# A change to a kernel

A Trainium2 kernel in raw Bass. Each change is traced through the code before it is run; then its result is given, and at the end why.

## The inputs

From the reference program:

~~~python
kernel_name = 'mk_xattn_ffn_d1_seqx_r4_8eb517'
~~~

The reference program's inputs, by name, type and shape:

~~~text
x: float32 [16, 256, 256]
ctx_1024: float32 [16, 256, 256]
L0_xattn_Wq1: float32 [256, 512]
L0_xattn_Wk1: float32 [256, 512]
L0_xattn_Wv1: float32 [256, 512]
L0_xattn_Wk2: float32 [256, 512]
L0_xattn_Wv2: float32 [256, 512]
L0_xattn_Wo: float32 [512, 256]
L0_xattn_bo: float32 [256]
L0_ffn_shared_w1: float32 [512, 256]
L0_ffn_shared_w2: float32 [256, 512]
L0_ffn_expert_w1: float32 [8, 512, 256]
L0_ffn_expert_w2: float32 [8, 256, 512]
L0_ffn_router_w: float32 [8, 256]
L0_ffn_ln_gamma: float32 [256]
L0_ffn_ln_beta: float32 [256]
~~~

## The kernel

This version passes the check below. Parts that the changes do not touch are left out, as marked.

~~~python
from contextlib import ExitStack
import concourse.bass as bass
from concourse import mybir
F32 = mybir.dt.float32
F16 = mybir.dt.float16
F32R = mybir.dt.float32r
I32 = mybir.dt.int32
U32 = mybir.dt.uint32
ALU = mybir.AluOpType
ACT = mybir.ActivationFunctionType
AX = mybir.AxisListType
P = 128
B, T, D = 16, 256, 256
HEADS, DH = 8, 64
INNER = HEADS * DH
KEYS = 2 * T
DC = D // P
IC = INNER // P
TB = T // P
KB = KEYS // P
UNITS = TB * HEADS
E, FW = 8, 512
FC = FW // P
EPS = 1e-5
QSCALE = DH ** -0.5
HSCALE = 16.0
RSCALE = 64.0
# ... lines 28 to 40 stand in the diff
FRONT = 12
K_JOBS = (K0, K1, K2, K3)
# ... lines 43 to 54 left out
LOAD_XB, RS_H, NORM_H, HI_H, LO_H, TURN_H = 8, 23, 25, 25, 26, 25
UP_AT = (30, 33)
# ... lines 57 to 63 stand in the diff
TURN_LAST, ROUTE_AT = 26, 30
WEIGHTS_AT = {-14: 0, -13: 1, -11: 2, -7: 3, -5: 4, 2: 5}
ROUTER_W, SHARED_ROW = range(2)
# ... lines 67 to 76 stand in the diff
        def bank(name):
            return ctx.enter_context(nc.psum_tensor(name, [P, 512], F32))
        def sem(name):
            return ctx.enter_context(nc.semaphore(name))
# ... lines 81 to 87 left out
        w_split = sb("w_split", [P, 2, 5, DC, INNER], F16)
        w_hi, w_lo = w_split[:, 0], w_split[:, 1]
# ... lines 90 to 96 left out
        shared_row = sb("shared_row", [P, D], F32)
# ... lines 98 to 113 left out
        q_st = sb("q_st", [P, 2, 2, IC, T], F16)
# ... lines 115 to 121 left out
        under = sb("under", [P, 1024], F16)
# ... lines 123 to 133 left out
        st2 = sb("st2", [P, TB, 6], F32)
        mv2 = sb("mv2", [P, TB, 2], F32)
# ... lines 136 to 143 stand in the diff
        seen = [sb(f"seen{i}", [P, TB, E], F16) for i in range(2)]
        place = sb("place", [P, TB, E], F32)
# ... lines 146 to 148 left out
        dest = sb("dest", [P, TB], F32)
        dest_at = sb("dest_at", [P, TILES], U32)
        expert_down = sb("expert_down", [P, E], F32)
        token_id = sb("token_id", [P, TILES], I32)
        th = sb("th", [P, 2, T], F32)
        gate = [sb(f"gate{i}", [P, 2, T], F32) for i in range(2)]
        g_hi = sb("g_hi", [P, FC, T], F16)
        g_lo = sb("g_lo", [P, FC, T], F16)
# ... lines 157 to 162 left out
        TBK = bank("TBK")
        const_ready = sem("const_ready")
# ... lines 165 to 221 left out
        h_lo_ready = sem("h_lo_ready")
# ... lines 223 to 231 left out
        prob_ready = sem("prob_ready")
        seen_ready = sem("seen_ready")
        placed = sem("placed")
        rank_read = sem("rank_read")
# ... lines 236 to 243 stand in the diff
        tiles_ready = sem("tiles_ready")
        absent_ready = sem("absent_ready")
# ... lines 246 to 251 left out
        r_ready = sem("r_ready")
# ... lines 253 to 259 left out
        row_in = [sem(f"row_in{i}") for i in range(RING)]
# ... lines 261 to 265 left out
        e_th = sem("e_th")
        e_g = sem("e_g")
# ... lines 268 to 273 stand in the diff
        def matrix_of(f):
            return {1: 0, 2: 2}.get(f, f + 1)
        def extra(n, at):
            return EXTRA_AT.get(n - at)
# ... lines 278 to 284 left out
        def due(n, at):
            i, rest = divmod(n - at, UNITS)
            return i if rest == 0 and 0 <= i < B else None
        def tiles(eng, step):
            def lookup(held):
                def expert(k, c, back):
                    if c - back not in held:
                        held[c - back] = eng.value_load(tile_ei[0:1, bass.ds(k - back, 1)], min_val=0, max_val=E - 1)
# ... lines 293 to 295 left out
            for k in range(-2, SLOTS + 3):
                step(k, k % RING, k // RING, lambda back, k=k: first(k, k, back))
        def tile_in_range(a):
            return not isinstance(a, int) or 0 <= a < SLOTS
        def is_static(b):
            return isinstance(b, int)
        def split_product(o, pairs):
            terms = [t for (lh, ll, rh, rl) in pairs for t in ((lh, rh), (lh, rl), (ll, rh))]
            for n, (l, r) in enumerate(terms):
                mm = nc.tensor.matmul(o, l, r, start=(n == 0), stop=(n == len(terms) - 1))
# ... lines 306 to 312 stand in the diff
        raw_down = w_raw[:, :].rearrange("p (c f) -> p c f", c=DC)
        fb2 = [a[:, :].rearrange("p (c t) -> p c t", c=2) for a in FB]
        fb_heads = [a[:, :].rearrange("p (h d) -> p h d", h=HEADS) for a in FB]
        last_columns = FB[0][:, :].rearrange("p (i c t) -> p i c t", i=TB, c=DC)
        tb2 = TBK[:, :].rearrange("p (c t) -> p c t", c=2)
# ... lines 318 to 320 left out
        diag = row[0][:, 0, 0:2 * P].rearrange("p (c t) -> p c t", c=DC)
# ... lines 322 to 335 left out
        last_tile = piece(1)
# ... lines 337 to 343 stand in the diff
        iota_expert = x_in[:, 1, 32:32 + E]
        iota_room = x_in[:, 1, 64:64 + E]
        iota_p = x_in[:, 1, 96:97]
        ones32 = x_in[:, 1, 128:128 + TILES]
# ... lines 348 to 354 stand in the diff
        e_up = [x1[:, 0:2, :].rearrange("p a b -> p (a b)"), x2[0][:, 0:2, :].rearrange("p a b -> p (a b)")]
# ... lines 356 to 360 left out
        e_res = [a[:, i * D:(i + 1) * D] for a, k in ((w_raw, 4), (above[:, :].bitcast(F32), 2), (under[:, :].bitcast(F32), 2))
                 for i in range(k)]
        def h16(t):
            return row[t % 2][:, :, 0:D].bitcast(F16)
        @block.sync
        def _(sp):
# ... lines 367 to 374 left out
            sp.dma_start(gamma_row[:, :], gamma.rearrange("(a n) -> a n", a=1).broadcast_to([P, D])).then_inc(gamma_in, 16)
            sp.dma_start(beta_row[:, :], beta.rearrange("(a n) -> a n", a=1).broadcast_to([P, D])).then_inc(beta_in, 16)
# ... lines 377 to 396 left out
            def turn_rows(t):
                sp.wait_ge(h_lo_ready, t + 1)
# ... lines 399 to 403 left out
            for n in range(FIRST, LAST):
                f = due(n, LOAD_C)
                if f is not None and f > 0:
# ... lines 407 to 409 left out
                if f is not None and f > 0:
# ... lines 411 to 413 left out
                if f is not None and f > 0:
# ... lines 415 to 418 left out
                if t is not None and t > 0:
                    sp.wait_ge(x2_ready, t * 2)
# ... lines 421 to 430 stand in the diff
                if extra(n, EXTRA_TURN):
                    turn_ternary(*extra(n, EXTRA_TURN))
                f = due(n, TURN_W)
                if f is not None and f > 0:
# ... lines 435 to 441 stand in the diff
                    sp.wait_ge(e_up_full, a - HT_RING + 1)
                sp.dma_start(e_ht[a % HT_RING], g_rows[a % RING][:, 0:D].bitcast(F16), transpose=True)\
                    .then_inc(e_ht_in[a % HT_RING], 16)
            sp.wait_ge(zeroed, 1)
# ... lines 446 to 454 stand in the diff
                if a == 0:
                    for first in range(LEAD):
# ... lines 457 to 462 stand in the diff
        @block.gpsimd
        def _(pool):
            g = nc.gpsimd
            g.memset(ident[:, :], 0.0).then_inc(const_ready, 1)
            g.memset(ident16[:, :], 0.0).then_inc(const_ready, 1)
            g.memset(below16[:, :], 1.0).then_inc(const_ready, 1)
            g.memset(ones[:, :], 1.0).then_inc(const_ready, 1)
            g.memset(ones16[:, :], 1.0).then_inc(const_ready, 1)
# ... lines 471 to 483 stand in the diff
            g.affine_select(out=below16[:, :], in_=below16[:, :], compare_op=ALU.is_gt, fill=0.0, base=0,
                            pattern=[[1, P]], channel_multiplier=-1).then_inc(const_ready, 1)
            def number_lines():
# ... lines 487 to 490 left out
                g.iota(room_tiles, [[ROOM, E], [P, TILES]], base=0, channel_multiplier=0,
# ... lines 492 to 496 left out
                g.iota(iota_room, [[ROOM, E]], base=0, channel_multiplier=0,
# ... lines 498 to 505 left out
            def row_scale(n, e, down):
                cols, width = (DC, FW) if down else (FC, D)
                pool.wait_ge(abs_ready, n + 1)
                g.tensor_scalar(w_abs[:, 0:cols], w_abs[:, 0:cols], 1.0 / width, EPS, ALU.mult, ALU.max)\
                    .then_inc(scale_ready, 1)
                pool.wait_ge(scale_ready, n + 1)
                g.tensor_scalar(w_half[:, 0, 0:cols], w_abs[:, 0:cols], 0.5, None, ALU.mult).then_inc(half_ready, 1)
                g.tensor_scalar(w_half[:, 1, 0:cols], w_abs[:, 0:cols], -0.5, None, ALU.mult).then_inc(half_ready, 1)
                if e == E and not down:
                    g.tensor_scalar(half_up[:, :], w_abs[:, :], 0.5, None, ALU.mult).then_inc(half_up_ready, 1)
                dst = (down_scale if down else up_scale)[:, e, 0:cols]
                g.tensor_scalar(dst, w_abs[:, 0:cols], 1.0 / HSCALE if down else HSCALE / 2, None, ALU.mult)\
                    .then_inc(half_ready, 1)
            def count_tokens(t):
# ... lines 520 to 522 left out
                g.tensor_tensor(seen[t % 2][:, 1, :], seen[t % 2][:, 0, :], hot16[:, 0, :], ALU.add).then_inc(seen_ready, 1)
                pool.wait_ge(seen_ready, t * 2 + 1)
                g.tensor_tensor(seen[(t + 1) % 2][:, 0, :], seen[t % 2][:, 1, :], hot16[:, 1, :], ALU.add).then_inc(seen_ready, 1)
                if t >= 2:
                    pool.wait_ge(scattered[t % 2], 16 * TB * (t // 2))
                g.tensor_copy(row[t % 2][:, :, TOKEN].bitcast(I32), token_id[:, t * TB:(t + 1) * TB]).then_inc(named, 1)
            def scatter(src, to, at, last):
                return g.indirect_dma_start(out=to, out_offset=bass.IndirectOffsetOnAxis(ap=at, axis=0),
                                            in_=src, in_offset=None, bounds_check=last, oob_is_err=False)
            def scatter_rows(t, i):
                if i == 0:
                    pool.wait_ge(placed, t * 2 + 2)
                    g.tensor_copy(dest_at[:, t * TB:(t + 1) * TB], dest[:, :]).then_inc(dest_ready, 1)
                    pool.wait_ge(dest_ready, t + 1)
# ... lines 537 to 544 stand in the diff
                g.tensor_tensor(gate[j][:, :, :], gate[j][:, :, :], sc, ALU.mult).then_inc(gated, 1)
            def gate_rest(t, j):
                pool.wait_ge(g_hi_ready, t * 2 + j + 1)
                g.tensor_tensor(g_lo[:, 2 * j:2 * j + 2, :], gate[j][:, :, :], g_hi[:, 2 * j:2 * j + 2, :],
                                ALU.subtract).then_inc(g_lo_ready, 1)
            for n in range(FIRST, LAST):
# ... lines 551 to 557 stand in the diff
                    count_tokens(t)
                if due(n, EARLY_COUNT) == B - 2:
                    count_tokens(B - 2)
                for i in range(TB):
                    t = due(n, SCATTER_AT[i])
                    if t is not None and t < B - 2:
                        scatter_rows(t, i)
                t = due(n, EARLY_SCATTER)
                if t == B - 2:
                    for i in range(TB):
                        scatter_rows(t, i)
                t = due(n, LO_H)
                if t is not None:
                    pool.wait_ge(h_hi_ready, t + 1)
                    g.tensor_tensor(h16(t)[:, :, D:2 * D], hn[:, :, :], h16(t)[:, :, 0:D], ALU.subtract).then_inc(h_lo_ready, 1)
                for j in range(2):
                    t = due(n, SCALE_G[j])
                    if t is not None:
                        gate_scale(t, j)
                    t = due(n, LO_G[j])
                    if t is not None:
                        gate_rest(t, j)
                f = due(n, SCALE_W)
                if f is not None and f > 0:
# ... lines 582 to 587 left out
                if f is not None:
                    pool.wait_ge(var1, f * 2 + 2)
                    g.tensor_scalar(ve1[:, :], mv1[:, :, 1], EPS, None, ALU.add).then_inc(ve1_ready, 1)
                    g.tensor_scalar(neg_mean1[:, :], mv1[:, :, 0], -1.0, None, ALU.mult).then_inc(ve1_ready, 1)
# ... lines 592 to 594 left out
                    g.tensor_tensor(shift1[:, :], neg_mean1[:, :], rs1[:, :], ALU.mult).then_inc(shift1_ready, 1)
                t = due(n, RS_H)
                if t is not None:
                    pool.wait_ge(var2, t * 2 + 2)
                    g.tensor_scalar(ve2[:, :], mv2[:, :, 1], 1.0 + EPS, EPS * EPS, ALU.mult, ALU.add)\
# ... lines 600 to 602 left out
                if n == LAST_T + UNITS + 1:
                    number_lines()
                    pool.wait_ge(tern_ready, 2 * E + 2)
# ... lines 606 to 623 stand in the diff
        def _(act):
            a_ = nc.scalar.activation
# ... lines 626 to 633 left out
            def prep_act(j):
# ... lines 635 to 638 left out
                else:
                    act.wait_ge(prep_full, j + 1)
                    a_(shared_row[:, :], TBK[:, 0:D], ACT.Copy).then_inc(prep_free, 1)
            def front_hi(f, j):
                k = j % 2
                act.wait_ge(f_full, f * FRONT + j + 1)
                if j in (FC_CTX, FC_X):
                    lo = T if j == FC_CTX else 0
                    a_(xt_hi[:, :, lo:lo + T], fb2[k], ACT.Copy).then_inc(f_hi, 1)
# ... lines 648 to 664 left out
            def round_rows(t):
                act.wait_ge(hn_ready, t + 1)
                if t >= 2:
                    act.wait_ge(scattered[t % 2], 16 * TB * (t // 2))
# ... lines 669 to 689 left out
            def tanh_up(t, j):
# ... lines 691 to 693 left out
                for c in range(2):
                    n = 2 * j + c
                    last = a_(th[:, c, :], tb2[:, c, :], ACT.Tanh, scale=half_up[:, n:n + 1])
                last.then_inc(th_ready, 1)
            for n in range(FIRST, LAST):
                for j in range(FRONT):
                    f = due(n, FRONT_AT[j] + 1)
                    if f is not None:
# ... lines 702 to 708 left out
                for i in range(TB):
                    t = due(n, OT_AT[i] + 1)
                    if t is not None:
                        split_ot(t, i)
                for j in range(2):
                    t = due(n, UP_AT[j] + 1)
                    if t is not None:
# ... lines 716 to 723 left out
                if f is not None:
                    normalise_front(f)
                t = due(n, HI_H)
                if t is not None:
# ... lines 728 to 731 left out
                if t is not None and t < B - 1:
                    weigh_experts(t)
                for j in range(2):
                    t = due(n, HI_G[j])
                    if t is not None:
# ... lines 737 to 739 left out
                if n == LAST_T + UP_AT[0] + 1:
                    act.wait_ge(zeroed, 1)
# ... lines 742 to 748 stand in the diff
                        a_(row_scales[:, 2 * e2:2 * e2 + 2, :], S[e2][:, :].rearrange("p (e d) -> p e d", e=2), ACT.Copy)\
# ... lines 750 to 756 stand in the diff
                if a == 0:
                    act.wait_ge(absent_ready, 1)
# ... lines 759 to 774 left out
            def step(k, r, n, expert):
                if tile_in_range(k):
                    scale_high(k, r % 2)
                    tanh(k, r % 2)
                if tile_in_range(k - 1):
# ... lines 780 to 782 left out
        def _(dve):
            v = nc.vector
            def weight_lo(n):
                dve.wait_ge(w_hi_ready, n + 1)
                if n < 5:
                    v.scalar_tensor_tensor(w_lo[:, n, :, :].rearrange("p c n -> p (c n)"), landing[n],
                                           WSCALE * QSCALE if n == WQ else WSCALE,
                                           w_hi[:, n, :, :].rearrange("p c n -> p (c n)"),
                                           ALU.mult, ALU.subtract).then_inc(w_lo_ready, 1)
                else:
                    v.scalar_tensor_tensor(wo_lo[:, :, :].rearrange("p c n -> p (c n)"), landing[5], WSCALE,
                                           wo_hi[:, :, :].rearrange("p c n -> p (c n)"),
                                           ALU.mult, ALU.subtract).then_inc(w_lo_ready, 1)
            def quantise(n, e, down, stage, f=None):
                cols, width = (DC, FW) if down else (FC, D)
                raw = raw_down if down else raw_up
                if stage == 0:
                    dve.wait_ge(raw_loaded, (n + 1) * 16)
                    at_least(dve, half_ready, n * 3)
                    v.tensor_reduce(w_abs[:, 0:cols], raw, AX.X, ALU.add, apply_absolute_value=True)\
                        .then_inc(abs_ready, 1)
                    return
                above_v = above[:, :].rearrange("p (b c d) -> p c b d", c=cols, d=P)
# ... lines 806 to 810 left out
                if n in spots:
                    below = under[:, :].rearrange("p (c w) -> p c w", c=cols)
                    side = w_half[:, 1, 0:cols].unsqueeze(2).broadcast_to([P, cols, width])
# ... lines 814 to 818 left out
                    for c in range(cols):
# ... lines 820 to 832 left out
                if stage >= 2:
# ... lines 834 to 836 left out
                    last = v.scalar_tensor_tensor(to, some.rearrange("p (b d) -> p b d", d=P), w_half[:, 0, c:c + 1],
# ... lines 838 to 849 left out
            def front_lo(f, j):
                k = j % 2
                dve.wait_ge(f_hi, f * FRONT + j + 1)
                if j in (FC_CTX, FC_X):
                    lo = T if j == FC_CTX else 0
                    v.tensor_tensor(xt_lo[:, :, lo:lo + T], fb2[k], xt_hi[:, :, lo:lo + T], ALU.subtract)\
                        .then_inc(f_lo, 1)
                elif j in V_JOBS:
                    v.scalar_tensor_tensor(v_st[f % 2][:, 1, V_JOBS[j], :, 0:DH], fb_heads[k], 1.0 / WSCALE,
                                           v_st[f % 2][:, 0, V_JOBS[j], :, 0:DH], ALU.mult, ALU.subtract).then_inc(f_lo, 1)
                elif j in (Q0, Q1):
                    s = 2 * int(j == Q1)
                    v.scalar_tensor_tensor(q_st[:, f % 2, 1, s:s + 2, :], fb2[k], 1.0 / WSCALE,
                                           q_st[:, f % 2, 0, s:s + 2, :], ALU.mult, ALU.subtract).then_inc(f_lo, 1)
                else:
                    c = K_JOBS.index(j)
                    v.scalar_tensor_tensor(k_st[f % 2][:, 1, c, :], FB[k][:, :], 1.0 / WSCALE, k_st[f % 2][:, 0, c, :],
                                           ALU.mult, ALU.subtract).then_inc(f_lo, 1)
            def normalise_heads(b, i):
# ... lines 869 to 872 left out
                v.tensor_tensor(o_sb[:, i, :].rearrange("p (h d) -> p h d", h=HEADS),
                                O[:, :].rearrange("p (h d) -> p h d", h=HEADS),
                                inv_sum[:, :].unsqueeze(2).broadcast_to([P, HEADS, DH]), ALU.mult).then_inc(normed, 1)
# ... lines 876 to 879 left out
            def residual(t, i):
# ... lines 881 to 885 left out
                if i == 0:
                    dve.wait_ge(xr_loaded, (t + 1) * 16)
                    at_least(dve, r_ready, t - 1)
                v.scalar_tensor_tensor(x2[t % 2][:, i, :], TBK[:, 0:D], 1.0 / WSCALE, xb[:, i, :], ALU.mult, ALU.add)\
# ... lines 890 to 906 left out
            def through_shared(t, j):
                dve.wait_ge(th_ready, t * 2 + j + 1)
                v.scalar_tensor_tensor(gate[j][:, :, :].rearrange("p c t -> p (c t)"),
                                       th[:, :, :].rearrange("p c t -> p (c t)"), 1.0, TBK[:, :],
                                       ALU.add, ALU.mult).then_inc(gate_ready, 1)
            def scale_down(t):
                dve.wait_ge(down_full, t + 1)
# ... lines 914 to 921 stand in the diff
                if t == 0:
                    dve.wait_ge(gamma_in, 16)
                    dve.wait_ge(beta_in, 16)
                else:
                    dve.wait_ge(h_lo_ready, t)
                for i in range(TB):
                    v.scalar_tensor_tensor(hn[:, i, :], x2[t % 2][:, i, :], mv2[:, i, 0:1], gamma_row[:, :],
                                           ALU.subtract, ALU.mult).then_inc(hx_ready, 1)
                dve.wait_ge(rs2_ready, t + 1)
                for i in range(TB):
                    dve.wait_ge(hx_ready, t * 2 + i + 1)
                    last = v.scalar_tensor_tensor(hn[:, i, :], hn[:, i, :], rs2[:, i:i + 1], beta_row[:, :], ALU.mult, ALU.add)
                last.then_inc(hn_ready, 1)
            def spread(ap, shape, axis):
                return ap.unsqueeze(axis).broadcast_to(shape)
            TE2 = [P, TB, E]
            def pick(t, stage, src):
# ... lines 939 to 947 left out
                    v.tensor_tensor(exps[:, :, :], lg, spread(top[:, :], TE2, 2), ALU.subtract).then_inc(shifted, 1)
# ... lines 949 to 955 stand in the diff
                else:
                    dve.wait_ge(picked, t * 4 + 4)
                    if t > 0:
                        dve.wait_ge(ranks_ready, t)
                        dve.wait_ge(seen_ready, t * 2)
                        dve.wait_ge(placed, t * 2 - 1)
                    v.tensor_tensor(hot16[:, :, :], score, spread(best[:, :], TE2, 2), ALU.is_equal).then_inc(hot_ready, 1)
            def probability(t, stage):
                if stage == 0:
                    dve.wait_ge(exps_ready, t + 1)
                    at_least(dve, prob_ready, t)
                    v.tensor_reduce(esum[:, :], exps[:, :, :], AX.X, ALU.add).then_inc(esum_ready, 1)
                    return
                dve.wait_ge(esum_ready, t + 1)
                if t >= 2:
                    dve.wait_ge(scattered[t % 2], 16 * TB * (t // 2))
                v.reciprocal(row[t % 2][:, :, PROB], esum[:, :]).then_inc(prob_ready, 1)
            def place_rows(t, stage, src):
                if stage == 0:
                    dve.wait_ge(ranks_ready, t + 1)
                    v.tensor_tensor(place[:, :, :], src[:, RANK:RANK + TB * E].rearrange("p (t e) -> p t e", e=E), hot16[:, :, :],
                                    ALU.mult).then_inc(placed, 1)
                else:
                    dve.wait_ge(placed, t * 2 + 1)
                    if t > 0:
                        dve.wait_ge(dest_ready, t)
                    v.tensor_reduce(dest[:, :], place[:, :, :], AX.X, ALU.add).then_inc(placed, 1)
# ... lines 983 to 999 left out
            def list_tiles():
# ... lines 1001 to 1003 left out
                then(v.tensor_reduce(tiles_of, steps32, AX.X, ALU.add))
                also(v.tensor_scalar(row_shift[:, 0:E - 1], tiles_of[:, 0:E - 1], -float(P), float(ROOM), ALU.mult, ALU.add))
                then(v.tensor_tensor_scan(tile_end, ones32[:, 0:E], tiles_of, 0.0, ALU.mult, ALU.add))
                also(v.scalar_tensor_tensor(last_tile, tile_end[:, E - 1:E], -1.0, tile_end[:, E - 2:E - 1], ALU.add, ALU.max))
                then(v.tensor_tensor(later, spread(ends, EB, 1), spread(iota_tile, EB, 2), ALU.is_le))
                also(v.tensor_tensor(moved, later, spread(row_shift[:, 0:E - 1], EB, 1), ALU.mult))
                then(v.tensor_scalar(tile_step, iota_tile, last_tile, float(P), ALU.min, ALU.mult))
                also(v.tensor_reduce(tile_at, moved, AX.X, ALU.add))
                then(v.tensor_reduce(tile_e, later, AX.X, ALU.add))
                also(v.tensor_tensor(tile_at, tile_at, tile_step, ALU.add))
                then(v.tensor_copy(tile_ei, tile_e))
                also(v.tensor_copy(tile_row, tile_at))
                also(v.tensor_tensor(owner, spread(tile_e, EA, 2), spread(iota_expert, EA, 1), ALU.is_equal))
                dve.wait_ge(dve_step, step[0])
                v.memset(pause[:, :], 0.0).then_inc(tiles_ready, 1)
            def list_absent():
# ... lines 1020 to 1028 left out
                for c in range(3):
                    last = v.tensor_tensor(scale_terms[:, c, :, :], owner, spread(up_scale[:, 0:E, 1 + c], EA, 1), ALU.mult)
# ... lines 1031 to 1035 left out
            for n in range(FIRST, LAST):
                if n == LAST_T + UNITS + 2:
                    dve.wait_ge(f_lo, B * FRONT)
                    dve.wait_ge(scores_ready, NU)
                    v.tensor_tensor(diag_all.rearrange("p (n k) -> p n k", k=P), spread(ident[:, :], [P, E * DC, P], 1),
                                    spread(down_scale[:, 0:E, :].rearrange("p e c -> p (e c)"), [P, E * DC, P], 2),
                                    ALU.mult).then_inc(dmat_ready, 1)
# ... lines 1043 to 1076 left out
                if n == 4:
                    dve.wait_ge(bo_hi_ready, 2)
                    v.scalar_tensor_tensor(bo_rows[32:33, :], bo_raw[1], WSCALE, bo_rows[32:33, :], ALU.mult, ALU.subtract)\
                        .then_inc(bo_lo_ready, 1)
                if n == 12:
                    dve.wait_ge(half_ready, 6)
                    for c in range(DC):
                        v.tensor_scalar(diag[:, c, :], ident[:, :], down_scale[:, E, c:c + 1], None, ALU.mult)\
                            .then_inc(diag_ready, 1)
                for stage, at in enumerate((SUM_W,) + TERN_W):
                    f = due(n, at)
                    if f is not None and f > 0:
                        quantise(matrix_of(f), f // 2, f % 2 == 1, stage, f)
                for i in range(TB):
                    b = due(n, HEADS * (i + 1) + LAG)
                    if b is not None:
                        normalise_heads(b, i)
                for j in range(FRONT):
                    f = due(n, FRONT_AT[j] + 1)
                    if f is not None:
                        front_lo(f, j)
                for stage in range(2):
                    t = due(n, PROB_AT[stage])
                    if t is not None and t < B - 1:
                        probability(t, stage)
                for stage in range(2):
                    t = due(n, EARLY_PLACE[stage])
# ... lines 1104 to 1106 left out
                if t is not None:
                    layernorm_tail(t)
                for i in range(TB):
                    t = due(n, OT_AT[i] + 1)
                    if t is not None:
                        rest_ot(t, i)
                    t = due(n, WO_AT[i] + 1)
                    if t is not None:
                        residual(t, i)
                for j in range(2):
                    t = due(n, UP_AT[j] + 1)
                    if t is not None and t < B - 1:
                        through_shared(t, j)
                t = due(n, DOWN_AT + 1)
                if t is not None:
                    scale_down(t)
            def name_slot(a):
                dve.wait_ge(row_in[a % RING], 16 * (a // RING + 1))
                v.tensor_tensor(slot_id[:, a:a + 1], g_rows[a % RING][:, TOKEN:TOKEN + 1].bitcast(I32),
                                absent_id[:, a:a + 1], ALU.bitwise_or).then_inc(e_id, 1)
            def gate_up(a, s, e):
# ... lines 1128 to 1130 left out
                v.tensor_tensor(e_up[s][:, 0:P].rearrange("p (c t) -> p c t", c=1),
                                S[s][:, 0:P].rearrange("p (c t) -> p c t", c=1),
                                spread(up_scale[:, bass.ds(e, 1), 0:1].rearrange("p a c -> p (a c)"), [P, 1, P], 2), ALU.mult).then_inc(e_u_low, 1)
            def through_gate(a, s):
# ... lines 1135 to 1137 left out
                v.scalar_tensor_tensor(e_gate[s], e_tanh[s], 1.0, e_up[s], ALU.add, ALU.mult).then_inc(e_g, 1)
# ... lines 1139 to 1141 left out
            def scale_out(a, s, e):
                dve.wait_ge(e_down_full, a + 1)
                if a >= OUTS:
# ... lines 1145 to 1151 stand in the diff
                if tile_in_range(k):
                    gate_up(k, r % 2, expert(0))
                if tile_in_range(k - 1):
                    through_gate(k - 1, (r + 1) % 2)
                if tile_in_range(k - 2):
                    gate_lo(k - 2, r % 2)
                if tile_in_range(k - 3):
# ... lines 1159 to 1169 stand in the diff
                    pe.wait_ge(rw_in, 16)
                    for c in range(DC):
# ... lines 1172 to 1177 left out
            def front_job(f, j):
# ... lines 1179 to 1197 left out
                elif j in V_JOBS:
                    jb = V_JOBS[j]
                    w = WV1 if jb < TB else WV2
                    cols = slice(jb * P, (jb + 1) * P)
                    last = split_product(FB[k][:, :], [(xt_hi[:, c, cols], xt_lo[:, c, cols], w_hi[:, w, c, :], w_lo[:, w, c, :])
                                                    for c in range(DC)])
                elif j in (Q0, Q1):
                    for i in range(2):
                        c0 = 2 * int(j == Q1) + i
                        cols = slice(c0 * P, (c0 + 1) * P)
                        last = split_product(fb2[k][:, i, :], [(w_hi[:, WQ, c, cols], w_lo[:, WQ, c, cols],
                                                             xt_hi[:, c, 0:T], xt_lo[:, c, 0:T]) for c in range(DC)])
                else:
                    c0 = K_JOBS.index(j)
                    cols = slice(c0 * P, (c0 + 1) * P)
                    for i, w in enumerate((WK1, WK2)):
                        last = split_product(fb2[k][:, i, :], [(w_hi[:, w, c, cols], w_lo[:, w, c, cols],
                                                                xt_hi[:, c, i * T:(i + 1) * T], xt_lo[:, c, i * T:(i + 1) * T])
# ... lines 1216 to 1269 left out
            def turn_heads(t, i):
# ... lines 1271 to 1275 left out
                else:
                    pe.wait_ge(x2_ready, t * 2 + 1)
                    if t > 1:
                        pe.wait_ge(placed, t * 2 - 3)
# ... lines 1280 to 1313 left out
            def down_shared(t):
# ... lines 1315 to 1320 left out
                for i in range(TB):
                    tok = slice(i * P, (i + 1) * P)
                    for c in range(FC):
                        mm(tb2[:, i, :], g_hi[:, c, tok], down16[:, E, c, :], start=(c == 0), stop=False)
                        last = mm(tb2[:, i, :], g_lo[:, c, tok], down16[:, E, c, :], start=False, stop=(c == FC - 1))
                last.then_inc(down_full, 1)
            for n in range(FIRST, LAST):
                if n in PREP_AT:
                    prep_job(PREP_AT[n])
                for j in range(FRONT):
                    f = due(n, FRONT_AT[j])
                    if f is not None:
# ... lines 1333 to 1336 left out
                for i in range(TB):
                    t = due(n, OT_AT[i])
                    if t is not None:
                        turn_heads(t, i)
                    t = due(n, WO_AT[i])
                    if t is not None:
# ... lines 1343 to 1345 left out
                if due(n, EARLY_RANKS) == B - 2:
# ... lines 1347 to 1351 left out
                if n == LAST_T + ROUTE_AT + 2:
                    pe.wait_ge(placed, B * 2 - 3)
# ... lines 1354 to 1359 left out
                t = due(n, DOWN_AT)
                if t is not None:
                    down_shared(t)
                for j in range(2):
                    t = due(n, UP_AT[j])
                    if t is not None:
# ... lines 1366 to 1368 left out
            pe.wait_ge(tiles_ready, 1)
            pe.wait_ge(rowscale_free, 4)
            pe.wait_ge(tern_moved, 16 * (2 * E + 2))
            def up(a, s, e):
# ... lines 1373 to 1376 left out
                for n in range(FC):
                    for c in range(DC):
                        w = up16[:, bass.ds(e, 1), c, n * P:(n + 1) * P].rearrange("p a f -> p (a f)")
# ... lines 1380 to 1382 left out
                last.then_inc(e_up_full, 1)
# ... lines 1384 to 1390 stand in the diff
                    last = mm(OE[s], e_gl[s][:, c * P:(c + 1) * P], w, start=False, stop=(c == FC - 1))
                last.then_inc(e_down_full, 1)
            def step(k, r, n, expert):
                if tile_in_range(k + 1):
                    up(k + 1, (r + 1) % 2, expert(-1))
                if tile_in_range(k - 2):
# ... lines 1397 to 1401 left out
def kernel(**inputs):
# ... lines 1403 to 1407 left out
    for name in _INS:
        a = np.ascontiguousarray(inputs[name])
        arrays[f"in_{name}"] = a
        args.append(nc.dram_tensor(f"in_{name}", a.shape, mybir.dt.from_np(a.dtype), kind="ExternalInput").ap())
    out = nc.dram_tensor("out", [B * T, D], F32, kind="ExternalOutput").ap()
    xattn_ffn(nc, *args, out)
    r = run_bass_kernel_spmd(nc, [arrays], core_ids=[0])
    return r.results[0]["out"].reshape(B, T, D)
~~~

## The check

Each version is built for the chip and then run in the instruction-level simulator with its race detector on. The run must end, and the outputs must be finite and agree with the reference within bounds. A version can fail by a data race, a semaphore race, a deadlock, NaN or inf, wrong values, a read of memory that it has not written, or a refusal by the build. The simulator fills memory that was never written with NaN and refuses most reads of bytes that still belong to an earlier tile.

## Change 1, to the kernel above

~~~diff
--- before.py
+++ after.py
@@ -28,13 +28,13 @@
 WSCALE = 64.0
 TILES = B * TB
 SLOTS = TILES + E - 1
-RING = 16
+RING = 8
 OUTS = 8
 HT_RING = 4
 LEAD = 2
 ABSENT = 8192
 ROOM = B * T + P
-WIDTH = D + 8
+HALF = D + 8
 PROB, TOKEN = D, D + 1
 RANK, SCORE = D + 64, D + 128
 FC_CTX, FC_X, Q0, K0, Q1, K1, V2, V3, K2, K3, V0, V1 = range(12)
@@ -57,7 +57,7 @@
 SCALE_G, HI_G, LO_G = (33, 35), (34, 35), (43, 36)
 EXP_AT, PROB_AT = 40, (41, 42)
 COUNT_AT = 42
-DOWN_AT, ADD_R, STORE_R = 44, 46, 47
+DOWN_AT, ADD_R = 44, 46
 SCATTER_AT = (53, 55)
 EXTRA_AT = {8: (1, E, True), 25: (3, E, False), 242: (2 * E + 1, 0, False)}
 EXTRA_LOAD, EXTRA_SCALE, EXTRA_TERN, EXTRA_TURN = -3, 1, (1, 2), 4
@@ -67,10 +67,10 @@
 PREP_AT = {3: ROUTER_W, 14: SHARED_ROW}
 PREP = 2
 FIRST, LAST = -17, NU + 33
-EARLY_COUNT, EARLY_RANKS, EARLY_PLACE, EARLY_SCATTER = 40, 41, (42, 43), 44
+EARLY_COUNT, EARLY_RANKS, EARLY_PLACE, EARLY_SCATTER = 40, 41, (42, 43), 46
 LAST_T = UNITS * (B - 1)
 def xattn_ffn(nc, x, ctx_in, wq1, wk1, wv1, wk2, wv2, wo, bo, sw1, sw2, ew1, ew2, router_w, gamma, beta, out):
-    rows = nc.dram_tensor("rows", [E * ROOM, WIDTH], F32, kind="Internal").ap()
+    rows = nc.dram_tensor("rows", [E * ROOM, 2 * HALF], F32, kind="Internal").ap()
     with ExitStack() as ctx:
         def sb(name, shape, dt):
             return ctx.enter_context(nc.sbuf_tensor(name, shape, dt))
@@ -136,8 +136,8 @@
         ve2 = sb("ve2", [P, TB], F32)
         rs2 = sb("rs2", [P, TB], F32)
         hn = sb("hn", [P, TB, D], F32)
-        row = [sb(f"row{i}", [P, TB, WIDTH], F32) for i in range(2)]
-        rest = [sb(f"rest{i}", [P, TB, D], F32) for i in range(2)]
+        row = [sb(f"row{i}", [P, TB, 2 * HALF], F32) for i in range(2)]
+        half_at = sb("half_at", [P, 2, TB], U32)
         ht = sb("ht", [P, TB, 2 * DC, P], F16)
         exps = sb("exps", [P, TB, E], F32)
         hot16 = sb("hot16", [P, TB, E], F16)
@@ -236,8 +236,10 @@
         dest_ready = sem("dest_ready")
         named = sem("named")
         scattered = [sem(f"scattered{i}") for i in range(2)]
-        r_stored = sem("r_stored")
-        last_r_stored = sem("last_r_stored")
+        halves_ready = sem("halves_ready")
+        h_scattered = sem("h_scattered")
+        r_scattered = sem("r_scattered")
+        rest_in = [sem(f"rest_in{i}") for i in range(RING)]
         zeroed = sem("zeroed")
         pads_ready = sem("pads_ready")
         padded = sem("padded")
@@ -268,6 +270,7 @@
         e_g_hi = sem("e_g_hi")
         e_g_lo = sem("e_g_lo")
         e_down_full = sem("e_down_full")
+        e_y = sem("e_y")
         e_out = sem("e_out")
         stored = [sem(f"stored{i}") for i in range(OUTS)]
         block = ctx.enter_context(nc.Block())
@@ -306,7 +309,7 @@
             return mm
         x_v = x.rearrange("b (t p) d -> b p t d", p=P)
         c_v = ctx_in.rearrange("b (t p) d -> b p t d", p=P)
-        out_v = out.rearrange("(b t p) d -> b p t d", p=P, t=TB)
+        half_rows = rows.rearrange("n (k c) -> (n k) c", k=2)
         ew1_v = ew1.rearrange("e (c p) d -> e p c d", p=P)
         ew2_v = ew2.rearrange("e (c p) f -> e p c f", p=P)
         raw_up = w_raw[:, :].rearrange("p (c d) -> p c d", c=FC)
@@ -337,7 +340,8 @@
         tile_ei, tile_row, absent_id, slot_id = (piece(SLOTS).bitcast(I32) for _ in range(4))
         slot_idx = slot_id.bitcast(U32)
         pad_at = piece(E).bitcast(I32)
-        zeros = under[:, :].bitcast(F32)[:, 0:WIDTH]
+        zeros = under[:, :].bitcast(F32)[:, 0:HALF]
+        pad_rows = zeros.unsqueeze(1).broadcast_to([P, 2, HALF])
         iota_tile = x_in[:, 0, 0:SLOTS]
         iota_tile128 = x_in[:, 0, 64:64 + SLOTS]
         room_tiles = c_in[:, 1, 0:E * TILES].rearrange("p (e t) -> p e t", e=E)
@@ -348,7 +352,7 @@
         diag_all = k_st[1][:, :, :, :].rearrange("p a b c -> p (a b c)").bitcast(F32)
         row_scales = k_st[0][:, :, :, :].rearrange("p a b c -> p (a b c)").bitcast(F32)\
             .rearrange("p (e d) -> p e d", e=E)
-        g_ring = w_split[:, :, :, :, :].rearrange("p a n c m -> p (a n c m)").bitcast(F32)[:, 0:RING * WIDTH]\
+        g_ring = w_split[:, :, :, :, :].rearrange("p a n c m -> p (a n c m)").bitcast(F32)[:, 0:RING * 2 * HALF]\
             .rearrange("p (r d) -> p r d", r=RING)
         g_rows = [g_ring[:, i, :] for i in range(RING)]
         e_ht = [a[:, c, :].rearrange("p (b t) -> p b t", t=P) for a in (xt_hi, xt_lo) for c in range(DC)]
@@ -421,10 +425,6 @@
                     sp.dma_start(xb[:, :, :], x_v[t]).then_inc(xr_loaded, 16)
                 if 0 <= n - 1 < NU:
                     turn_probs(n - 1)
-                t = due(n, STORE_R)
-                if t is not None and t < B - 1:
-                    sp.wait_ge(r_ready, t + 1)
-                    sp.dma_start(out_v[t], rest[t % 2][:, :, :]).then_inc(r_stored, 16)
                 t = due(n, TURN_H)
                 if t is not None and t < B - 1:
                     turn_rows(t)
@@ -435,7 +435,8 @@
                     turn_ternary(matrix_of(f), f // 2, f % 2 == 1)
             def load_rows(a):
                 at = sp.value_load(tile_row[0:1, bass.ds(a, 1)], min_val=0, max_val=E * ROOM - P)
-                sp.dma_start(g_rows[a % RING], rows[bass.ds(at, P), :]).then_inc(row_in[a % RING], 16)
+                cols = HALF if a < RING else 2 * HALF
+                sp.dma_start(g_rows[a % RING][:, 0:cols], rows[bass.ds(at, P), 0:cols]).then_inc(row_in[a % RING], 16)
             def turn_tile(a):
                 sp.wait_ge(row_in[a % RING], 16 * (a // RING + 1))
                 if a >= HT_RING:
@@ -446,9 +447,10 @@
             sp.wait_ge(pads_ready, 1)
             for e in range(4):
                 at = sp.value_load(pad_at[0:1, e:e + 1], min_val=0, max_val=E * ROOM - P)
-                sp.dma_start(rows[bass.ds(at, P), :], zeros).then_inc(padded, 16)
+                sp.dma_start(rows[bass.ds(at, P), :].rearrange("p (k c) -> p k c", k=2), pad_rows).then_inc(padded, 16)
             for i in range(2):
-                sp.wait_ge(scattered[i], 16 * TB * (B // 2))
+                sp.wait_ge(scattered[i], 16 * TB * (B // 2 - i))
+            sp.wait_ge(h_scattered, 16 * TB)
             sp.wait_ge(padded, 16 * E)
             sp.wait_ge(tiles_ready, 1)
             for a in range(SLOTS):
@@ -457,6 +459,8 @@
                         load_rows(first)
                 if a + LEAD < SLOTS:
                     if a + LEAD >= RING:
+                        if a + LEAD == RING:
+                            sp.wait_ge(r_scattered, 16 * TB)
                         sp.wait_ge(e_out, a + LEAD - RING + 1)
                     load_rows(a + LEAD)
                 turn_tile(a)
@@ -471,13 +475,14 @@
             g.memset(minus_half[:, :], -0.5).then_inc(const_ready, 1)
             g.memset(bo_rows[:, :], 0.0).then_inc(const_ready, 1)
             for a in row:
-                g.memset(a[:, :, D:WIDTH], 0.0).then_inc(const_ready, 1)
+                for half in range(2):
+                    g.memset(a[:, :, half * HALF + D:(half + 1) * HALF], 0.0).then_inc(const_ready, 1)
             g.iota(expert_down[:, :], [[-1, E]], base=E, channel_multiplier=0,
                    allow_small_or_imprecise_dtypes=True).then_inc(const_ready, 1)
             g.iota(token_id[:, :], [[P, TILES]], base=0, channel_multiplier=1).then_inc(const_ready, 1)
             g.iota(seen[0][:, 0, :], [[ROOM // P, E]], base=0, channel_multiplier=0,
                    allow_small_or_imprecise_dtypes=True).then_inc(const_ready, 1)
-            pool.wait_ge(const_ready, 12)
+            pool.wait_ge(const_ready, 14)
             for m in (ident, ident16):
                 g.affine_select(out=m[:, :], in_=m[:, :], compare_op=ALU.not_equal, fill=1.0, base=0,
                                 pattern=[[-1, P]], channel_multiplier=1).then_inc(const_ready, 1)
@@ -537,8 +542,20 @@
                     pool.wait_ge(prob_ready, t + 1)
                     pool.wait_ge(named, t + 1)
                     pool.wait_ge(h_lo_ready, t + 1)
+                    pool.wait_ge(r_ready, t + 1)
                 scatter(row[t % 2][:, i, :], rows, dest_at[:, t * TB + i:t * TB + i + 1], E * ROOM - 1)\
                     .then_inc(scattered[t % 2], 16)
+            def scatter_last_heads():
+                pool.wait_ge(placed, B * 2)
+                g.tensor_scalar(half_at[:, 0, :], dest[:, :], 2.0, None, ALU.mult).then_inc(halves_ready, 1)
+                g.tensor_scalar(half_at[:, 1, :], dest[:, :], 2.0, 1.0, ALU.mult, ALU.add).then_inc(halves_ready, 1)
+                pool.wait_ge(halves_ready, 1)
+                pool.wait_ge(prob_ready, B)
+                pool.wait_ge(named, B)
+                pool.wait_ge(h_lo_ready, B)
+                for i in range(TB):
+                    scatter(row[(B - 1) % 2][:, i, 0:HALF], half_rows, half_at[:, 0, i:i + 1], 2 * E * ROOM - 1)\
+                        .then_inc(h_scattered, 16)
             def gate_scale(t, j):
                 pool.wait_ge(gate_ready, t * 2 + j + 1)
                 sc = up_scale[:, E, 2 * j:2 * j + 2].unsqueeze(2).broadcast_to([P, 2, T])
@@ -551,7 +568,7 @@
                 t = due(n, ADD_R)
                 if t is not None:
                     pool.wait_ge(shared_ready, t + 1)
-                    r = rest[t % 2][:, :, :]
+                    r = row[t % 2][:, :, HALF:HALF + D]
                     g.tensor_tensor(r, r, x2[t % 2][:, :, :], ALU.add).then_inc(r_ready, 1)
                 t = due(n, COUNT_AT)
                 if t is not None and t < B - 2:
@@ -606,18 +623,24 @@
                     g.memset(zeros, 0.0).then_inc(zeroed, 1)
                 if n == LAST_T + ROUTE_AT + 1:
                     count_tokens(B - 1)
-                    for i in range(TB):
-                        scatter_rows(B - 1, i)
+                    scatter_last_heads()
             pool.wait_ge(r_ready, B)
-            g.dma_start(out=out_v[B - 1], in_=rest[(B - 1) % 2][:, :, :]).then_inc(last_r_stored, 16)
-            pool.wait_ge(r_stored, 16 * (B - 1))
-            pool.wait_ge(last_r_stored, 16)
+            pool.wait_ge(halves_ready, 2)
+            for i in range(TB):
+                scatter(row[(B - 1) % 2][:, i, HALF:2 * HALF], half_rows, half_at[:, 1, i:i + 1], 2 * E * ROOM - 1)\
+                    .then_inc(r_scattered, 16)
+            pool.wait_ge(tiles_ready, 1)
+            pool.wait_ge(padded, 16 * E)
+            pool.wait_ge(scattered[0], 16 * TB * (B // 2))
+            pool.wait_ge(scattered[1], 16 * TB * (B // 2 - 1))
+            pool.wait_ge(r_scattered, 16 * TB)
+            for a in range(RING):
+                at = pool.value_load(tile_row[0:1, a:a + 1], min_val=0, max_val=E * ROOM - P)
+                g.dma_start(out=g_rows[a][:, HALF:2 * HALF], in_=rows[bass.ds(at, P), HALF:2 * HALF]).then_inc(rest_in[a], 16)
             for a in range(SLOTS):
                 pool.wait_ge(e_id, a + 1)
                 pool.wait_ge(e_out, a + 1)
-                g.indirect_dma_start(out=out, out_offset=bass.IndirectOffsetOnAxis(ap=slot_idx[:, a:a + 1], axis=0),
-                                     in_=e_res[a % OUTS], in_offset=None, bounds_check=B * T - 1, oob_is_err=False,
-                                     compute_op=ALU.add).then_inc(stored[a % OUTS], 16)
+                scatter(e_res[a % OUTS], out, slot_idx[:, a:a + 1], B * T - 1).then_inc(stored[a % OUTS], 16)
             for i in range(OUTS):
                 pool.wait_ge(stored[i], 16 * len(range(i, SLOTS, OUTS)))
         @block.scalar
@@ -742,7 +765,7 @@
                     act.wait_ge(pads_ready, 1)
                     for e in range(4, E):
                         at = act.value_load(pad_at[0:1, e:e + 1], min_val=0, max_val=E * ROOM - P)
-                        nc.scalar.dma_start(rows[bass.ds(at, P), :], zeros).then_inc(padded, 16)
+                        nc.scalar.dma_start(rows[bass.ds(at, P), :].rearrange("p (k c) -> p k c", k=2), pad_rows).then_inc(padded, 16)
                 if n == LAST_T + UP_AT[1] + 2:
                     for e2 in range(4):
                         act.wait_ge(rowscale_full, e2 + 1)
@@ -750,7 +773,7 @@
                             .then_inc(rowscale_free, 1)
                 if n == 3:
                     act.wait_ge(bo_in, 32)
-                    act.wait_ge(const_ready, 15)
+                    act.wait_ge(const_ready, 17)
                     for i in range(2):
                         a_(bo_rows[32 * i:32 * i + 1, :], bo_raw[i], ACT.Copy, scale=WSCALE).then_inc(bo_hi_ready, 1)
             def scale_high(a, s):
@@ -914,8 +937,8 @@
                 if t == 0:
                     dve.wait_ge(prep_free, PREP)
                 if t >= 2:
-                    dve.wait_ge(r_stored, 16 * (t - 1))
-                v.tensor_tensor(rest[t % 2][:, :, :], tb2, shared_row[:, :].unsqueeze(1).broadcast_to([P, TB, D]),
+                    dve.wait_ge(scattered[t % 2], 16 * TB * (t // 2))
+                v.tensor_tensor(row[t % 2][:, :, HALF:HALF + D], tb2, shared_row[:, :].unsqueeze(1).broadcast_to([P, TB, D]),
                                 ALU.mult).then_inc(shared_ready, 1)
             def layernorm_tail(t):
                 dve.wait_ge(var2, t * 2 + 2)
@@ -949,7 +972,7 @@
                 elif stage == 2:
                     dve.wait_ge(picked, t * 4 + 2)
                     if t == 0:
-                        dve.wait_ge(const_ready, 15)
+                        dve.wait_ge(const_ready, 17)
                     v.tensor_tensor(score, score, spread(expert_down[:, :], TE2, 1), ALU.mult).then_inc(picked, 1)
                     dve.wait_ge(picked, t * 4 + 3)
                     v.tensor_reduce(best[:, :], score, AX.X, ALU.max).then_inc(picked, 1)
@@ -1145,7 +1168,13 @@
                     dve.wait_ge(stored[a % OUTS], 16 * (a // OUTS))
                 v.scalar_tensor_tensor(e_res[a % OUTS], OE[s], g_rows[a % RING][:, PROB:PROB + 1],
                                        row_scales[:, bass.ds(e, 1), :].rearrange("p a d -> p (a d)"),
-                                       ALU.mult, ALU.mult).then_inc(e_out, 1)
+                                       ALU.mult, ALU.mult).then_inc(e_y, 1)
+            def add_residual(a):
+                if a < RING:
+                    dve.wait_ge(rest_in[a], 16)
+                dve.wait_ge(row_in[a % RING], 16 * (a // RING + 1))
+                dve.wait_ge(e_y, a + 1)
+                v.tensor_tensor(e_res[a % OUTS], e_res[a % OUTS], g_rows[a % RING][:, HALF:HALF + D], ALU.add).then_inc(e_out, 1)
             def step(k, r, n, expert):
                 if k == 3:
                     dve.wait_ge(rowscale_free, 4)
@@ -1159,11 +1188,13 @@
                     scale_out(k - 3, (r + 1) % 2, expert(3))
                 if tile_in_range(k - 2):
                     name_slot(k - 2)
+                if tile_in_range(k - 3):
+                    add_residual(k - 3)
             tiles(dve, step)
         @block.tensor
         def _(pe):
             mm = nc.tensor.matmul
-            pe.wait_ge(const_ready, 15)
+            pe.wait_ge(const_ready, 17)
             def prep_job(j):
                 at_least(pe, prep_free, j)
                 if j == ROUTER_W:
@@ -1384,7 +1415,7 @@
             def down(a, s, e):
                 pe.wait_ge(e_g_lo, a + 1)
                 if not (is_static(a) and a < 2):
-                    pe.wait_ge(e_out, a - 1)
+                    pe.wait_ge(e_y, a - 1)
                 for c in range(FC):
                     w = down16[:, bass.ds(e, 1), c, :].rearrange("p a d -> p (a d)")
                     mm(OE[s], e_gh[s][:, c * P:(c + 1) * P], w, start=(c == 0), stop=False)
~~~

### Trace

1. The diff, in order.
- Constants: `RING` 16 to 8; `WIDTH` 264 becomes `HALF` 264; `STORE_R` goes; `EARLY_SCATTER` 44 to 46.
- DRAM `rows` widens to 528 columns. `row` widens likewise, `rest` goes, `half_at` [P,2,2] U32 comes.
- Semaphores: `r_stored` and `last_r_stored` go; `halves_ready`, `h_scattered`, `r_scattered`, 8 `rest_in` and `e_y` come; `row_in` shrinks by 8.
- Views: `half_rows`, `pad_rows`, `g_ring` at 8x528; `out_v` goes.
- Sync: the rest store goes; `load_rows` takes 264 or 528 columns; new waits.
- Pool: four tail memsets, `const_ready` 14 and 17; `scatter_rows` waits `r_ready`; `scatter_last_heads`; `ADD_R` writes `row`; second-half loads; plain scatter into `out`.
- Act: wider pads. DVE: `scale_down` writes `row`; `add_residual`. PE: `down` waits `e_y`.

2. Space. `row` grows from 4224 to 8448 bytes a partition, `rest` frees 4096, `half_at` adds 16: net +144. The total cannot be formed and the growth is small. `g_ring` needs 8*528 = 4224 floats, as 16*264 did, and `w_split` holds 2*5*2*512 halves = 5120 floats. `zeros` takes 264 of the 512 floats in `under`. Semaphores net +2.

3. `const_ready`. Memsets: five, then `minus_half` and `bo_rows` = 7, then 4 tails = 11, then 3 iotas = 14. The affine selects add 3, so 17. The three printed 15s are all changed. `diag` lies in columns 0:256 of `row[0]`, outside both tails and outside HALF:HALF+D.

4. Is every byte of a scattered row written? Columns 0:256 come from `h16`, 256 from PROB, 257 from TOKEN, 258:264 from the memset, 264:520 from `scale_down` and `ADD_R`, 520:528 from the second memset. `scatter_rows` waits `prob_ready`, `named`, `h_lo_ready` and now `r_ready, t + 1`. No gap remains.

5. Can the new `r_ready` wait block Pool on itself? For t=0, `ADD_R` runs at n=46 and the scatter at 53. For t=13: 254 and 261. For t=14: both at n=224+46=270, and in the Pool loop `ADD_R` stands before the `EARLY_SCATTER` block. The old value 44 would have blocked; 46 does not. At 270 Pool waits `shared_ready` 15, from DVE's `scale_down(14)` at n=269, fed by PE `down_shared` at 268 and `LO_G` at 267. `place_rows(15)` needs `dest_ready` 15, but it follows scores begun at n=270, so DVE has reached `scale_down(14)` first; its exact place is left out.

6. Reuse of `row`. `scale_down(t)` waits `scattered[t % 2]` at 32*(t//2). For t=2 that is 32, from t=0. For t=15 it is 224: t=1,3,...,13 are seven tiles of two scatters, 7*32 = 224, and t=15 no longer counts here. `round_rows`, `probability` and `count_tokens` ask for the same 224 at most. Sync asks `16 * TB * (B // 2 - i)`: 256 and 224. Pool asks 256 and 224. All can be met, and all mean complete sets.

7. The last tile. `scatter_last_heads` waits `placed` 32, so `dest` is final. `dest_ready` now ends at 15; the printed waits reach `wait_ge(dest_ready, t)` with t=15, which is met by `scatter_rows(14)`. The indices 2*dest and 2*dest+1 stay below 2*8*4224 = 67584, exact in fp32, converted to U32 as `dest_at` was. `halves_ready` 1 covers the first multiply and 2 the second, in Pool's strict order. Row n of `rows` is rows 2n and 2n+1 of `half_rows`, so head and residual land where a whole row would. The residual half waits `r_ready, B`.

8. May Sync read too early? Loads for a<8 read columns 0:264 after `h_scattered`, `padded` and both `scattered`. The residual scatter of t=15 may still run, but it writes only columns 264:528 of its rows: disjoint bytes. At a=6, a+LEAD equals RING and Sync waits `r_scattered` 32, before the first 528-column load. Pool's second-half loads wait `r_scattered`, `padded` and `tiles_ready`.

9. Overwriting of `g_rows`. `tiles_ready` comes from DVE after its `list_tiles` pass; the DVE loop waits `f_lo, B * FRONT` at n=258, so front reads of `w_split` lie behind it, provided `list_tiles` follows, whose call is left out. In the ring, load 8 waits `e_out` 1, given by `add_residual(0)` after it waited `rest_in[0]`, so Pool's write there is complete. `name_slot(0)` is at step 2 and `add_residual(0)` at step 3 of DVE. The transpose reader is behind `e_up_full`, hence behind `e_y`. Load 38 waits `e_out` 31; the same holds.

10. DVE hazards and deadlock. `add_residual` waits `e_y, a + 1`, which closes the same-engine read of `e_res` that the Trainium skill's Vector page says drain alone does not protect. `scale_out(8)` waits `stored[0]` 16, and Pool scatters slot 0 after `e_id` 1 and `e_out` 1, both earlier on DVE. Pool issues all eight second-half loads before that loop, and they wait on nothing from DVE's tile steps. For a=38, step 41 is the last of `range(-2, 42)`. No cycle appears.

11. PE. `down(a)` waits `e_y` at a-1, that is `scale_out(a-2)`, the reader of `OE[s]`; `add_residual` does not touch PSUM. For a=2, `e_y` 1. Correct.

12. Plain scatter instead of add into `out`. Pad rows have TOKEN 0; a plain write of zero at token 0 would destroy that row. Does `absent_id` mask pads by partition, or only repeated tiles? `slot_id` ORs `absent_id[:, a:a+1]` over all partitions, and `iota_p` and `iota_tile128` exist beside it, which suggests a test of 128*a+p against a count. The body of `list_absent` is left out. The DMA page of the Trainium skill says that repeated indices within one accumulating scatter lose addends, so the earlier adding form also wanted pads masked. This is the one point that unseen lines decide. With the mask, each token is written exactly once, and `out` needs no initial value; slots past the last tile are dropped by `bounds_check`.

13. Pads. The source `zeros.unsqueeze(1).broadcast_to([P, 2, HALF])` repeats 264 zeros; the same page allows a source to repeat. Both halves of each pad row are zero, so residual reads of pads are finite. Sync does four and Act four: `padded` 128.

14. Weighing. No wait, count, index or lifetime was found at fault. The riskiest new access is the plain write into `out` with padded rows, guarded by the OR with `absent_id`; next is Sync's head load beside the residual scatter, closed by the disjoint columns and by `sp.wait_ge(r_scattered, 16 * TB)`. The forecast is a pass, with wrong values in token 0 as the main remaining risk.

Verdict before the run: it passes the check (chance of passing: 77 in 100).

### Result

The version passed the check. It also gave the right result on a Trainium2 chip.

## Why change 1 passed

A near version deadlocked:

~~~text
DeadlockException: Deadlock detected!
simulate(): machine quiescent with 16 timeline(s) still parked — deadlock:
  Core 0: PL waits for an instruction of its own.
  Core 0: PL is stuck at I-3134 (RegisterMove, just before kernel.py:535): r_ready (Sem208) is 14 and must be >= 15. PL I-3140 (TensorTensor, kernel.py:572) would add 1, but comes 4 instructions after this wait, on the same engine; 1 more instruction would add to it.
  Core 0: ACT is stuck at I-5832 (TensorLoad, kernel.py:767): pads_ready (Sem198) is 0 and must be >= 1. DVE I-8922 (TensorCopy, kernel.py:1013) would add 1, but DVE is stuck at it.
[cut]
~~~

From that version to this one:

~~~diff
--- before.py
+++ after.py
@@ -68,5 +68,5 @@
 PREP = 2
 FIRST, LAST = -17, NU + 33
-EARLY_COUNT, EARLY_RANKS, EARLY_PLACE, EARLY_SCATTER = 40, 41, (42, 43), 45
+EARLY_COUNT, EARLY_RANKS, EARLY_PLACE, EARLY_SCATTER = 40, 41, (42, 43), 46
 LAST_T = UNITS * (B - 1)
 def xattn_ffn(nc, x, ctx_in, wq1, wk1, wv1, wk2, wv2, wo, bo, sw1, sw2, ew1, ew2, router_w, gamma, beta, out):
~~~

The easiest place to break is the new wait in `scatter_rows`: `pool.wait_ge(r_ready, t + 1)`. Pool itself increments `r_ready`, in the `ADD_R` block, so on every pass that add must be issued before the wait. A queue taken in order cannot reach an increment behind its own wait. The message shows this, and the Trainium skill's PSUM page calls the GpSimd queue strict FIFO.

For ordinary tiles `SCATTER_AT` is 53, seven units after `ADD_R` at 46. The early path for t = B - 2 = 14 is the tight one. `ADD_R` falls at n = 224 + 46 = 270. With `EARLY_SCATTER` 46 the scatter falls at 270 too, and in Pool's loop the `ADD_R` block stands above the scatter blocks, so the add comes first.

The near version, at 45, scatters at n = 269. Its message agrees: `r_ready` is 14 and must be 15, and I-3140, the add, comes 4 instructions after the wait on the same engine. ACT's wait on `pads_ready` is likely a consequence: it needs DVE's I-8922, where DVE is stuck.

For the last tile, the residual half goes out after the loop, behind `pool.wait_ge(r_ready, B)`, where all 16 adds have been issued.

The trace in hindsight. Step 5 decided the case: it put both events of tile 14 at n = 270, read the block order in Pool's loop, and said that the old 44 would block. The value 44 itself was not run; 45 was, and it deadlocked for that reason.

Step 12 rested on the left-out body of `list_absent` and guessed from `iota_p` and `iota_tile128` that pad rows are masked. The right result, in the simulator and on the chip, settles that the plain write into `out` works for these inputs, though not how the mask is formed. Steps 5 and 9 also leaned on unseen places: the call of `place_rows(15)` and the call of `list_tiles`. The finished run shows no cycle or race there.

To carry over. When a wait is added on a semaphore that the same engine increments, work out the loop trip of wait and increment for every path, the early one for a single tile included, and where the trips are equal read which block stands first.
